# A change to a kernel

A Trainium2 kernel in Tile for eight cores. Each change is traced through the code before it is run; then its result is given, and at the end why.

## The inputs

From the reference program:

~~~python
kernel_name = 'mk_recurrent_d1_jaxref_r8_8102f9'
~~~

The reference program's inputs, by name, type and shape, before any split over the cores:

~~~text
L0_attn_x: bfloat16 [8, 1024, 128]
L0_attn_W_qk: bfloat16 [128, 1024]
L0_attn_b_qk: bfloat16 [1024]
L0_attn_W_v: bfloat16 [128, 512]
L0_attn_b_v: bfloat16 [512]
L0_attn_W_out: bfloat16 [512, 128]
L0_attn_b_out: bfloat16 [128]
L0_attn_ln_gamma: bfloat16 [128]
L0_attn_ln_beta: bfloat16 [128]
L0_ffn_Wg: bfloat16 [8, 128]
L0_ffn_W1: bfloat16 [8, 256, 128]
L0_ffn_b1: bfloat16 [8, 256]
L0_ffn_W2: bfloat16 [8, 256, 128]
L0_ffn_b2: bfloat16 [8, 256]
L0_ffn_W3: bfloat16 [8, 128, 256]
L0_ffn_b3: bfloat16 [8, 128]
~~~

## The kernel

This version passes the check below.

~~~python
from concourse import mybir
import concourse.bass as bass
BF = mybir.dt.bfloat16
F32 = mybir.dt.float32
U32 = mybir.dt.uint32
I32 = mybir.dt.int32
AF = mybir.ActivationFunctionType
ALU = mybir.AluOpType
AX = mybir.AxisListType
P = 128
NT = 8
H = 8
NE = 8
CAP = 384
NSLOT = NE * CAP
EPS = 1e-5
SHIFT = 40.0
RS2 = 2 ** -0.5
BURST = 25
def input_shard_spec():
    return {"L0_attn_x": (("core_a", "core_b", "hbm"), None, None)}
def kernel(tc, ins, outs):
    body(tc, ins, outs)
def body(tc, ins, outs):
    nc = tc.nc
    out = outs[0]
    x = ins["L0_attn_x"]
    V, A, G, T, SP = nc.vector, nc.scalar, nc.gpsimd, nc.tensor, nc.sync
    with tc.sbuf_pool(name="c", bufs=1) as c, tc.sbuf_pool(name="w", bufs=2) as w, \
            tc.tile_pool(name="dr", bufs=1, space=bass.MemoryType.DRAM) as dr, \
            tc.psum_pool(name="ps_s", bufs=2) as ps_s, tc.psum_pool(name="ps_o", bufs=2) as ps_o, \
            tc.psum_pool(name="ps_m", bufs=2) as ps_m:
        y_t = {}
        def mt(shape, dt, name):
            while len(lag) >= (1 if y_t else 2):
                lag.pop(0)()
            return ps_m.tile(shape, dt, name=name, tag="m")
        bad = c.tile([1, 1], I32, name="bad")
        region = tc.manual_schedule()
        region.__enter__()
        x_sb = c.tile([P, NT, P], BF, name="x_sb")
        xv = x[0, :, :].rearrange("(p t) d -> p t d", p=P)
        SP.dma_start(out=x_sb[:, 0:4, :], in_=xv[:, 0:4, :])
        SP.dma_start(out=x_sb[:, 4:8, :], in_=xv[:, 4:8, :])
        wqk = c.tile([P, 1024], BF, name="wqk")
        SP.dma_start(out=wqk[:], in_=ins["L0_attn_W_qk"][:, :])
        wg_n = c.tile([NE, P], BF, name="wg_n")
        SP.dma_start(out=wg_n[:], in_=ins["L0_ffn_Wg"][:, :])
        bqk = c.tile([4, 256], BF, name="bqk")
        SP.dma_start(out=bqk[:], in_=ins["L0_attn_b_qk"][:].rearrange("(c f) -> c f", c=4))
        wv = c.tile([P, 512], BF, name="wv")
        SP.dma_start(out=wv[:], in_=ins["L0_attn_W_v"][:, :])
        A.preload_act_table(AF.Sqrt)
        ident = c.tile([P, P], BF, name="ident")
        G.memset(ident[:], 0.0)
        G.affine_select(out=ident[:], in_=ident[:], pattern=[[-1, P]], compare_op=ALU.not_equal,
                        fill=1.0, base=0, channel_multiplier=1)
        zer = c.tile([P, 3 * P], BF, name="zer")
        V.memset(zer[:], 0.0)
        epst = c.tile([P, 1], F32, name="epst")
        V.memset(epst[:], EPS)
        xg_d = dr.tile([NSLOT, P], BF, name="xg_d")
        eo_d = dr.tile([NSLOT, P], BF, name="eo_d")
        SP.dma_start(out=xg_d[:, :].rearrange("(p a r) h -> p a (r h)", p=P, a=8),
                     in_=zer[:].unsqueeze(1).to_broadcast([P, 8, 3 * P]))
        w1T = c.tile([P, 1, 2048], BF, name="w1T")
        w2T = c.tile([P, 1, 2048], BF, name="w2T")
        w3T = c.tile([P, 2, 1024], BF, name="w3T")
        SP.dma_start_transpose(out=w1T[:], in_=ins["L0_ffn_W1"][:, :, :].rearrange("e f h -> (e f) h"))
        SP.dma_start_transpose(out=w2T[:], in_=ins["L0_ffn_W2"][:, :, :].rearrange("e f h -> (e f) h"))
        b1n = c.tile([NE, 256], BF, name="b1n")
        SP.dma_start(out=b1n[:], in_=ins["L0_ffn_b1"][:, :])
        b2n = c.tile([NE, 256], BF, name="b2n")
        SP.dma_start(out=b2n[:], in_=ins["L0_ffn_b2"][:, :])
        wo = c.tile([P, 4, P], BF, name="wo")
        SP.dma_start(out=wo[:], in_=ins["L0_attn_W_out"][:, :].rearrange("(c p) h -> p c h", p=P))
        SP.dma_start_transpose(out=w3T[:], in_=ins["L0_ffn_W3"][:, :, :].rearrange("e h f -> (e h) f"))
        bvn = c.tile([4, P], BF, name="bvn")
        SP.dma_start(out=bvn[:], in_=ins["L0_attn_b_v"][:].rearrange("(c f) -> c f", c=4))
        bo = c.tile([1, P], BF, name="bo")
        SP.dma_start(out=bo[:], in_=ins["L0_attn_b_out"][:].rearrange("(o h) -> o h", o=1))
        bet = c.tile([P, P], BF, name="bet")
        SP.dma_start(out=bet[:], in_=ins["L0_attn_ln_beta"][:].rearrange("(o h) -> o h", o=1).broadcast_to([P, P]))
        b3b = c.tile([P, NE * P], BF, name="b3b")
        SP.dma_start(out=b3b[:], in_=ins["L0_ffn_b3"][:, :].rearrange("(o e) h -> o (e h)", o=1).broadcast_to([P, NE * P]))
        gam = c.tile([P, P], BF, name="gam")
        SP.dma_start(out=gam[:], in_=ins["L0_attn_ln_gamma"][:].rearrange("(o h) -> o h", o=1).broadcast_to([P, P]))
        iotaE = c.tile([P, 2, NT, NE], U32, name="iotaE")
        G.iota(iotaE[:], pattern=[[0, 2 * NT], [1, NE]], base=0, channel_multiplier=0)
        eC = c.tile([P, NT, NE], F32, name="eC")
        G.iota(eC[:], pattern=[[0, NT], [CAP, NE]], base=0, channel_multiplier=0, allow_small_or_imprecise_dtypes=True)
        onesP = c.tile([P, P], BF, name="onesP")
        G.memset(onesP[:], 1.0)
        lst = c.tile([P, P], BF, name="lst")
        G.affine_select(out=lst[:], in_=onesP[:], pattern=[[1, P]], compare_op=ALU.is_gt,
                        fill=0.0, base=0, channel_multiplier=-1)
        st = c.tile([P, NT, 3], F32, name="st")
        rstd = c.tile([P, NT], F32, name="rstd")
        xn = c.tile([P, NT, P], BF, name="xn")
        xnT = c.tile([P, NT * P], BF, name="xnT")
        xT = c.tile([P, NT * P], BF, name="xT")
        def stats(pr):
            V.bn_stats(out=st[:, 2 * pr:2 * pr + 2, :].rearrange("p a b -> p (a b)"),
                       in_=x_sb[:, 2 * pr:2 * pr + 2, :].rearrange("p t d -> p d t"))
        sd = c.tile([P, NT], F32, name="sd")
        def sdev(hf):
            sl = slice(4 * hf, 4 * hf + 4)
            A.activation(out=sd[:, sl], in_=st[:, sl, 2], func=AF.Sqrt, bias=epst[:], scale=1.0 / P)
        def recip(hf):
            sl = slice(4 * hf, 4 * hf + 4)
            V.reciprocal(out=rstd[:, sl], in_=sd[:, sl])
        units_on = []
        def warm(n, cols=384):
            ps = mt([P, 1, 512], F32, "wm") if units_on else ps_s.tile([P, 2, 512], F32, name="s", tag="s")
            for _ in range(n):
                T.matmul(ps[:, 0, 0:cols], zer[:, 0:P], zer[:, 0:cols], start=True, stop=True)
        def norm_x(eng, t):
            eng.tensor_scalar(out=xn[:, t, :], in0=x_sb[:, t, :], scalar1=st[:, t, 1:2], scalar2=rstd[:, t:t + 1],
                              op0=ALU.subtract, op1=ALU.mult)
        lag = []
        hold = [False]
        def evict_later(f):
            if hold[0]:
                lag.append(f)
            else:
                f()
        def flush():
            while lag:
                lag.pop(0)()
        def trans(dst, srcs, name, evict):
            n = len(srcs)
            tp = mt([P, 512], BF, name)
            for i, s in enumerate(srcs):
                T.transpose(tp[:, i * P:(i + 1) * P], s, ident[:])
            evict_later(lambda: V.tensor_copy(out=dst, in_=tp[:, 0:n * P]))
        qT = [c.tile([P, 1024], BF, name=f"qT{i}") for i in range(4)]
        kT = [c.tile([P, 1024], BF, name=f"kT{i}") for i in range(4)]
        vA = c.tile([P, NT, H, 65], BF, name="vA")
        wqk_v = wqk[:].rearrange("p (c f j) -> p c f j", c=4, j=2)
        bqf = c.tile([P, 2, 4], F32, name="bqf")
        def proj(i, j, hf, eng="v"):
            ps = mt([P, 512], F32, "pj")
            T.matmul(ps[:], wqk_v[:, i, :, j], xnT[:, hf * 512:(hf + 1) * 512], start=True, stop=True)
            dst = (qT if j == 0 else kT)[i][:, hf * 512:(hf + 1) * 512]
            evict_later(lambda: V.tensor_scalar(out=dst, in0=ps[:], scalar1=bqf[:, j, i:i + 1], scalar2=None, op0=ALU.add))
        def proj_v(t):
            ps = mt([P, 512], F32, "pv_")
            T.matmul(ps[:], xnT[:, t * P:(t + 1) * P], wv[:], start=True, stop=True)
            evict_later(lambda: V.tensor_copy(out=vA[:, t, :, 0:64], in_=ps[:].rearrange("p (h d) -> p h d", h=H)))
        units = []
        blks = []
        for (i, t0, nt) in [(0, 0, 4), (0, 4, 4), (1, 0, 4), (1, 4, 4), (2, 0, 4), (3, 0, 4), (2, 4, 2), (3, 4, 2),
                            (2, 6, 2), (3, 6, 2)]:
            kpu = 4 // nt
            b = len(blks)
            blks.append((i, t0, nt, len(units), 8 // kpu))
            for u in range(8 // kpu):
                units.append((i, t0, nt, [u * kpu + k for k in range(kpu)], b, u))
        NU = len(units)
        s_tiles, p_tiles = {}, {}
        emitted = set()
        def S(u):
            emitted.add(u)
            i, t0, nt, kts, b, _ = units[u]
            Q = nt * P
            s = ps_s.tile([P, 2, 512], F32, name="s", tag="s")
            for k, kt in enumerate(kts):
                for a in range(2):
                    T.matmul(s[:, a, k * Q:(k + 1) * Q], kT[i][a * 64:(a + 1) * 64, kt * P:(kt + 1) * P],
                             qT[i][a * 64:(a + 1) * 64, t0 * P:(t0 + nt) * P], start=True, stop=True)
            s_tiles[u] = s
        def E(u):
            pt = w.tile([P, 2, 512], BF, name="pt", tag="pt", bufs=14)
            A.activation(out=pt[:], in_=s_tiles.pop(u)[:], func=AF.Exp, scale=0.125, bias=-SHIFT)
            p_tiles[u] = pt
        o_tiles = {}
        oT = [c.tile([P, 1024], BF, name=f"oT{i}") for i in range(4)]
        rcall = c.tile([P, 2, 4, NT], F32, name="rcall")
        def PV(u):
            i, t0, nt, kts, b, k0 = units[u]
            Q = nt * P
            one = nt <= 2
            if b not in o_tiles:
                o_tiles[b] = [ps_o.tile([P, 512], F32, name="o", tag="o") for _ in range(1 if one else 2)]
            pt = p_tiles.pop(u)
            for a in range(2):
                o = o_tiles[b][0 if one else a]
                for k, kt in enumerate(kts):
                    for j in range(nt):
                        off = ((a * nt + j) if one else j) * 65
                        T.matmul(o[:, off:off + 65], pt[:, a, k * Q + j * P:k * Q + (j + 1) * P], vA[:, kt, 2 * i + a, :],
                                 start=(kt == 0 and j == 0 and (a == 0 or not one)), stop=(kt == NT - 1 and j == nt - 1 and (a == 1 or not one)))
        on_t = {}
        def onorm(b):
            i, t0, nt, _, _ = blks[b]
            on = w.tile([P, nt, 2, 64], BF, name="on", tag="on")
            ob = o_tiles.pop(b)
            na = 2 // len(ob)
            for n, o in enumerate(ob):
                ov = o[:, 0:na * nt * 65].rearrange("p (a j d) -> p a j d", a=na, j=nt)
                rc = rcall[:, n * na:(n + 1) * na, i, t0:t0 + nt]
                V.reciprocal(out=rc, in_=ov[:, :, :, 64])
                V.tensor_tensor(out=on[:, :, n * na:(n + 1) * na, :].rearrange("p j a d -> p a j d"), in0=ov[:, :, :, 0:64],
                                in1=rc.unsqueeze(3).to_broadcast([P, na, nt, 64]), op=ALU.mult)
            on_t[b] = on
        def otrans(b):
            i, t0, nt, _, _ = blks[b]
            on = on_t.pop(b)
            trans(oT[i][:, t0 * P:(t0 + nt) * P], [on[:, j, :, :].rearrange("p a d -> p (a d)") for j in range(nt)], "tpo", "v")
        wgT = c.tile([P, 2 * NE], BF, name="wgT")
        slot = c.tile([P, 2, NT], U32, name="slot")
        w12 = c.tile([P, 2, NT], F32, name="w12")
        gt = {}
        def g_wg(part):
            if part == 0:
                gt["sm"] = c.tile([NE, 1], F32, name="wgs")
                V.tensor_reduce(out=gt["sm"][:], in_=wg_n[:], op=ALU.add, axis=AX.X)
            elif part == 1:
                gt["nm"] = c.tile([NE, 1], F32, name="wgm")
                V.tensor_scalar(out=gt["nm"][:], in0=gt["sm"][:], scalar1=1.0 / P, scalar2=None, op0=ALU.mult)
            else:
                nm = gt["nm"]
                hl = c.tile([NE, 2, P], BF, name="wghl")
                V.tensor_scalar(out=hl[:, 0, :], in0=wg_n[:], scalar1=nm[:], scalar2=None, op0=ALU.subtract)
                V.scalar_tensor_tensor(out=hl[:, 1, :], in0=wg_n[:], scalar=nm[:], in1=hl[:, 0, :], op0=ALU.subtract, op1=ALU.subtract)
                gt["hl"] = hl
        def biasT():
            tp = mt([P, 512], BF, "tpg")
            bv = bqk[:].rearrange("c (f j) -> c f j", j=2)
            for j in range(2):
                T.transpose(tp[:, 4 * j:4 * j + 4], bv[:, :, j], ident[0:4, 0:4])
            V.tensor_copy(out=bqf[:], in_=tp[:, 0:8].rearrange("p (j c) -> p j c", j=2))
        def g_wgT():
            tp = mt([P, 512], BF, "tpg")
            for j in range(2):
                T.transpose(tp[:, 8 * j:8 + 8 * j], gt["hl"][:, j, :], ident[0:8, 0:8])
            V.tensor_copy(out=wgT[:], in_=tp[:, 0:16])
        def g_logits():
            lp = mt([P, NT, NE], F32, "lp")
            for t in range(NT):
                for j in range(2):
                    T.matmul(lp[:, t, :], xT[:, t * P:(t + 1) * P], wgT[:, j * NE:(j + 1) * NE], start=(j == 0), stop=(j == 1))
            lg = c.tile([P, NT, NE], F32, name="lg")
            V.tensor_copy(out=lg[:], in_=lp[:])
            gt["lg"] = lg
        def g_top():
            m8 = c.tile([P, NT, 8], F32, name="m8")
            for t in range(NT):
                V.max(out=m8[:, t, :], in_=gt["lg"][:, t, :])
            gt["m8"] = m8
        def g_idx():
            i8 = c.tile([P, NT, 8], U32, name="i8")
            gt["i8"] = i8
            for t in range(NT):
                V.max_index(out=i8[:, t, :], in_max=gt["m8"][:, t, :], in_values=gt["lg"][:, t, :])
        def g_mask():
            mk = c.tile([P, 2, NT, NE], BF, name="mk")
            V.tensor_tensor(out=mk[:], in0=iotaE[:], op=ALU.is_equal,
                            in1=gt["i8"][:, :, 0:2].rearrange("p t k -> p k t").unsqueeze(3).to_broadcast([P, 2, NT, NE]))
            gt["mk"] = mk
        def g_sum():
            mk = gt["mk"]
            M = c.tile([P, NT, NE], BF, name="M")
            V.tensor_tensor(out=M[:], in0=mk[:, 0, :, :], in1=mk[:, 1, :, :], op=ALU.add)
            gt["M"] = M
        def g_pos():
            M = gt["M"]
            pp = mt([P, NT, NE], F32, "pp")
            T.matmul(pp[:, :, :], lst[:], M[:, :, :], start=True, stop=False)
            for dd in range(1, NT):
                T.matmul(pp[:, dd:NT, :], onesP[:], M[:, 0:NT - dd, :], start=False, stop=(dd == NT - 1))
            posC = c.tile([P, NT, NE], F32, name="posC")
            V.tensor_tensor(out=posC[:], in0=pp[:], in1=eC[:], op=ALU.add)
            gt["posC"] = posC
        def g_slot1():
            ms = c.tile([P, 2, NT, NE], F32, name="ms")
            V.tensor_tensor(out=ms[:], in0=gt["posC"][:].unsqueeze(1).to_broadcast([P, 2, NT, NE]), in1=gt["mk"][:], op=ALU.mult)
            gt["ms"] = ms
        def g_slot2():
            slf = c.tile([P, 2, NT], F32, name="slf")
            V.tensor_reduce(out=slf[:], in_=gt["ms"][:], op=ALU.add, axis=AX.X)
            V.tensor_copy(out=slot[:], in_=slf[:])
        def pop1():
            if lag:
                lag.pop(0)()
        scat = []
        def g_scatter():
            for t in range(NT):
                for k in range(2):
                    ins_ = G.indirect_dma_start(out=xg_d[:, :], out_offset=bass.IndirectOffsetOnAxis(ap=slot[:, k, t:t + 1], axis=0),
                                                in_=xn[:, t, :], in_offset=None, oob_is_err=False)
                    if scat:
                        tc.declare_no_dep(ins_.ins, group="scat", reason="scatters write disjoint rows")
                    ins_ = ins_.ins
                    tc.add_to_no_dep_group("scat", ins_)
                    scat.append(ins_)
        gd = c.tile([P, NT], F32, name="gd")
        gw = c.tile([P, NT], F32, name="gw")
        def g_w1():
            V.tensor_tensor(out=gd[:], in0=gt["m8"][:, :, 0], in1=gt["m8"][:, :, 1], op=ALU.subtract)
            V.tensor_tensor(out=gd[:], in0=gd[:], in1=rstd[:], op=ALU.mult)
        def g_w2():
            A.activation(out=gw[:], in_=gd[:], func=AF.Tanh, scale=0.5)
        okt = c.tile([P, 2], F32, name="okt")
        def check_counts():
            pm = w.tile([P, NT, NE], F32, name="pm")
            mx = w.tile([P, 1], F32, name="pmx")
            V.tensor_tensor(out=pm[:], in0=gt["posC"][:], in1=eC[:], op=ALU.subtract)
            V.tensor_tensor(out=pm[:], in0=pm[:], in1=gt["M"][:], op=ALU.mult)
            V.tensor_reduce(out=mx[:], in_=pm[:].rearrange("p t e -> p (t e)"), op=ALU.max, axis=AX.X)
            V.tensor_scalar(out=okt[:, 0:1], in0=mx[:], scalar1=CAP - 0.5, scalar2=None, op0=ALU.is_lt)
        okr = c.tile([P, 8 * NT], F32, name="okr")
        def check_sums(part):
            rc = rcall[:].rearrange("p a i t -> p (a i t)")
            if part == 0:
                V.tensor_scalar(out=okr[:], in0=rc, scalar1=1e25, scalar2=okt[:, 0:1], op0=ALU.is_le, op1=ALU.mult)
            elif part == 1:
                V.scalar_tensor_tensor(out=okr[:], in0=rc, scalar=1e-30, in1=okr[:], op0=ALU.is_ge, op1=ALU.mult)
            else:
                V.tensor_reduce(out=gt["r", 6][:, 2 * P:2 * P + 1], in_=okr[:], op=ALU.min, axis=AX.X)
        def g_weights():
            for k in range(2):
                V.tensor_scalar(out=w12[:, k, :], in0=gw[:], scalar1=0.5 - k, scalar2=0.5, op0=ALU.mult, op1=ALU.add)
        bT = c.tile([P, 2, 2, NE], F32, name="bT")
        cst = c.tile([P, P], BF, name="cst")
        G.memset(cst[:], 0.0)
        xgT = c.tile([P, NE, CAP], BF, name="xgT")
        sg, hTs = {}, {}
        def consts():
            tp = mt([P, 512], BF, "tpc")
            for k, bn in enumerate((b1n, b2n)):
                bv = bn[:].rearrange("e (c f) -> e f c", c=2)
                for cc in range(2):
                    o = (k * 2 + cc) * 8
                    T.transpose(tp[:, o:o + 8], bv[:, :, cc], ident[0:8, 0:8])
            T.transpose(tp[:, 32:36], bvn[:], ident[0:4, 0:4])
            V.tensor_copy(out=bT[:].rearrange("p k c e -> p (k c e)"), in_=tp[:, 0:32])
            bvb = c.tile([P, 4], BF, name="bvb")
            V.tensor_copy(out=bvb[:], in_=tp[:, 32:36])
            gt["bvb"] = bvb
        def consts2():
            cp = mt([1, P], F32, "cp")
            for i in range(4):
                T.matmul(cp[:], gt["bvb"][:, i:i + 1], wo[:, i, :], start=(i == 0), stop=False)
            T.matmul(cp[:], onesP[0:1, 0:1], bo[:], start=False, stop=True)
            V.tensor_copy(out=cst[0:1, :], in_=cp[:])
        def xload():
            for q in range(4):
                ld = SP.dma_start_transpose(out=xgT[:, 2 * q:2 * q + 2, :].rearrange("p a b -> p (a b)").unsqueeze(1),
                                            in_=xg_d[2 * q * CAP:(2 * q + 2) * CAP, :])
                for si in scat:
                    tc.add_manual_dep(ld.ins, si.name,
                                      mybir.DependencyInfo(mybir.DependencyClass.Sync, mybir.DependencyReason.DATA), reason="all scattered rows")
        def silu(e):
            g = ps_s.tile([P, 2, 512], F32, name="s", tag="s")
            sg[e] = w.tile([P, 2, CAP], BF, name="sg", tag="sg", bufs=8)
            for fc in range(2):
                T.matmul(g[:, fc, 0:CAP], w1T[:, 0, (2 * e + fc) * P:(2 * e + fc + 1) * P], xgT[:, e, :], start=True, stop=True)
            for fc in range(2):
                A.activation(out=sg[e][:, fc, :], in_=g[:, fc, 0:CAP], func=AF.Silu, bias=bT[:, 0, fc, e:e + 1], scale=1.0)
        def vpair(e):
            hT = hTs[e] = w.tile([P, 2, CAP], BF, name="hT", tag="hT", bufs=8)
            for fc in range(2):
                v = mt([P, CAP], F32, "v")[:]
                n = 2 * e + fc
                T.matmul(v, w2T[:, 0, n * P:(n + 1) * P], xgT[:, e, :], start=True, stop=True)
                V.scalar_tensor_tensor(out=hT[:, fc, :], in0=v, scalar=bT[:, 1, fc, e:e + 1], in1=sg[e][:, fc, :], op0=ALU.add, op1=ALU.mult)
        def eout(e):
            flush()
            eo = mt([P, 3, P], F32, "eo")
            for j in range(3):
                for fc in range(2):
                    T.matmul(eo[:, j, :], hTs[e][:, fc, j * P:(j + 1) * P], w3T[:, fc, e * P:(e + 1) * P], start=(fc == 0), stop=(fc == 1))
            eos = w.tile([P, 3, P], BF, name="eos", tag="eos", bufs=3)
            V.tensor_tensor(out=eos[:], in0=eo[:], in1=b3b[:, e * P:(e + 1) * P].unsqueeze(1).to_broadcast([P, 3, P]), op=ALU.add)
            SP.dma_start(out=eo_d[e * CAP:(e + 1) * CAP, :].rearrange("(j p) h -> p j h", p=P), in_=eos[:])
        G2 = c.tile([P, NT, P], F32, name="G2")
        U2 = c.tile([P, NT, P], F32, name="U2")
        bx = c.tile([P, NT, P], F32, name="bx")
        eg = c.tile([P, NT, 2, P], BF, name="eg")
        mo = c.tile([P, NT, P], F32, name="mo")
        def gather():
            for t in range(NT):
                for k in range(2):
                    G.indirect_dma_start(out=eg[:, t, k, :], out_offset=None, in_=eo_d[:, :],
                                         in_offset=bass.IndirectOffsetOnAxis(ap=slot[:, k, t:t + 1], axis=0), oob_is_err=False)
        def comb_ops(t):
            return [lambda: V.tensor_scalar(out=mo[:, t, :], in0=eg[:, t, 0, :], scalar1=w12[:, 0, t:t + 1], scalar2=None, op0=ALU.mult),
                    lambda: V.scalar_tensor_tensor(out=mo[:, t, :], in0=eg[:, t, 1, :], scalar=w12[:, 1, t:t + 1], in1=mo[:, t, :],
                                                   op0=ALU.mult, op1=ALU.add)]
        def comb(t):
            for f in comb_ops(t):
                f()
        def weave(a, b):
            while a or b:
                if a:
                    a.pop(0)()
                if b:
                    b.pop(0)()
        gamc = c.tile([P, P], F32, name="gamc")
        gth = c.tile([P, NT, P], F32, name="gth")
        gz = c.tile([P, NT, P], F32, name="gz")
        def z0(t0, nt):
            sl = slice(t0, t0 + nt)
            A.activation(out=gth[:, sl, :], in_=mo[:, sl, :], func=AF.Tanh, scale=0.5)
        def z2(t0, nt):
            sl = slice(t0, t0 + nt)
            V.scalar_tensor_tensor(out=gz[:, sl, :], in0=gth[:, sl, :], scalar=1.0, in1=mo[:, sl, :], op0=ALU.add, op1=ALU.mult)
        def z3(t0, nt, eng):
            sl = slice(t0, t0 + nt)
            eng.tensor_tensor(out=U2[:, sl, :], in0=gz[:, sl, :], in1=bx[:, sl, :], op=ALU.mult)
        def z4(t0, nt, eng):
            sl = slice(t0, t0 + nt)
            eng.tensor_tensor(out=G2[:, sl, :], in0=gz[:, sl, :], in1=gamc[:].unsqueeze(1).to_broadcast([P, nt, P]), op=ALU.mult)
        def z5(t0, nt, eng):
            sl = slice(t0, t0 + nt)
            eng.tensor_tensor(out=U2[:, sl, :], in0=U2[:, sl, :], in1=x_sb[:, sl, :], op=ALU.add)
        def ymm(t0, nt, j, pairs=range(4)):
            if t0 not in y_t:
                y_t[t0] = mt([P, nt, P], F32, "y")
            y = y_t[t0]
            sl = slice((t0 + j) * P, (t0 + j + 1) * P)
            if 0 in pairs:
                T.matmul(y[:, j, :], onesP[:], cst[:], start=(j == 0), stop=False)
            for i in pairs:
                T.matmul(y[:, j, :], oT[i][:, sl], wo[:, i, :], start=False, stop=(i == 3 and j == nt - 1))
        def ostat(t0, nt):
            y = y_t[t0]
            if ("o", t0) not in gt:
                gt["o", t0] = (c.tile([P, nt, 3], F32, name=f"st2_{t0}"), c.tile([P, nt], F32, name=f"rs2_{t0}"))
            st2, rs2 = gt["o", t0]
            if nt == 1:
                s6 = c.tile([P, 6], F32, name=f"s6_{t0}")
                V.bn_stats(out=s6[:], in_=y[:, 0, :])
                V.bn_aggr(out=st2[:, 0, 1:3], in_=s6[:])
            else:
                for j in range(0, nt, 2):
                    V.bn_stats(out=st2[:, j:j + 2, :].rearrange("p a b -> p (a b)"), in_=y[:, j:j + 2, :].rearrange("p t d -> p d t"))
        def newton_ops(t0, nt, eng):
            st2, y = gt["o", t0]
            if ("nw", t0) not in gt:
                gt["nw", t0] = (c.tile([P, nt], F32, name=f"ve2_{t0}"), c.tile([P, nt], F32, name=f"nwa_{t0}"))
            v, a = gt["nw", t0]
            ops = [lambda: eng.tensor_scalar(out=v[:], in0=st2[:, :, 2], scalar1=1.0 / P, scalar2=EPS, op0=ALU.mult, op1=ALU.add),
                   lambda: eng.tensor_scalar(out=y[:].bitcast(I32), in0=v[:].bitcast(I32), scalar1=-0.5, scalar2=1597463007.0,
                                             op0=ALU.mult, op1=ALU.add)]
            for _ in range(2):
                ops += [lambda: eng.tensor_tensor(out=a[:], in0=y[:], in1=y[:], op=ALU.mult),
                        lambda: eng.tensor_tensor(out=a[:], in0=a[:], in1=v[:], op=ALU.mult),
                        lambda: eng.tensor_scalar(out=a[:], in0=a[:], scalar1=-0.5, scalar2=1.5, op0=ALU.mult, op1=ALU.add),
                        lambda: eng.tensor_tensor(out=y[:], in0=y[:], in1=a[:], op=ALU.mult)]
            return ops
        def onewton(t0, nt, eng):
            weave(newton_ops(t0, nt, eng), [])
        def osqrt(t0):
            st2, rs2 = gt["o", t0]
            A.activation(out=rs2[:], in_=st2[:, :, 2], func=AF.Sqrt, bias=epst[:], scale=1.0 / P)
        def orecip(t0):
            rs2 = gt["o", t0][1]
            V.reciprocal(out=rs2[:], in_=rs2[:])
        tmps = {}
        def make_res(t0, nt):
            if ("r", t0) not in gt:
                gt["pad", t0] = 2 if t0 == 6 else 0
                gt["r", t0] = c.tile([P, nt * P + gt["pad", t0]], BF, name=f"res{t0}")
                if gt["pad", t0]:
                    G.memset(gt["r", t0][:, nt * P:], 0.0)
        def otmp(t0, j):
            if (t0, j) not in tmps:
                tmps[t0, j] = tmp = w.tile([P, P], F32, name="tmp", tag="tmp", bufs=4)
                V.scalar_tensor_tensor(out=tmp[:], in0=y_t[t0][:, j, :], scalar=gt["o", t0][0][:, j, 1:2], in1=G2[:, t0 + j, :], op0=ALU.subtract, op1=ALU.mult)
        def ofin(t0, nt, j):
            st2, rs2 = gt["o", t0]
            make_res(t0, nt)
            res = gt["r", t0]
            otmp(t0, j)
            tmp = tmps.pop((t0, j))
            V.scalar_tensor_tensor(out=res[:, j * P:(j + 1) * P], in0=tmp[:], scalar=rs2[:, j:j + 1], in1=U2[:, t0 + j, :], op0=ALU.mult, op1=ALU.add)
            if j == nt - 1:
                y_t.pop(t0)
        def osend(t0, nt):
            res = gt["r", t0]
            if ("e", t0) not in gt:
                gt["e", t0] = c.tile([P, 8, nt * P + gt["pad", t0]], BF, name=f"every{t0}")
            every = gt["e", t0]
            with tc.collective(replica_groups=[list(range(8))], shared_outs=[every[:]], sems=1) as cc:
                (recv,) = cc.sems
                inc = cc.remote_dma_broadcast_einops(every[:], res[:], remote_sem=recv, repeat="R p f -> S p R f")
                cc.wait_inc(recv, inc, acquire=[every[:]])
        def ostore(t0, nt):
            SP.dma_start(out=out[:, :, :].rearrange("r (p t) h -> p r (t h)", p=P)[:, :, t0 * P:(t0 + nt) * P], in_=gt["e", t0][:, :, 0:nt * P])
        outblk = [(0, 4), (4, 2), (6, 2)]
        def slow():
            for t in range(NT):
                for i in range(4):
                    on = w.tile([P, 2, 64], BF, name="fon", tag="fon")
                    for a in range(2):
                        r = slice(a * 64, (a + 1) * 64)
                        s = ps_s.tile([P, 2, 512], F32, name="s", tag="s")
                        for k in range(2):
                            T.matmul(s[:, k, :], qT[i][r, t * P:(t + 1) * P], kT[i][r, k * 512:(k + 1) * 512], start=True, stop=True)
                        nb = w.tile([P, 1], F32, name="fnb", tag="fnb")
                        V.tensor_reduce(out=nb[:], in_=s[:].rearrange("p a b -> p (a b)"), op=ALU.max, axis=AX.X)
                        V.tensor_scalar(out=nb[:], in0=nb[:], scalar1=-0.125, scalar2=None, op0=ALU.mult)
                        pe = w.tile([P, 2, 512], BF, name="pt", tag="pt", bufs=14)
                        A.activation(out=pe[:], in_=s[:], func=AF.Exp, scale=0.125, bias=nb[:])
                        tp = ps_o.tile([P, 1024], BF, name="o", tag="o")
                        for k in range(NT):
                            T.transpose(tp[:, k * P:(k + 1) * P], pe[:].rearrange("p a b -> p (a b)")[:, k * P:(k + 1) * P], ident[:])
                        pT = w.tile([P, 2, 512], BF, name="pt", tag="pt", bufs=14)
                        pv = pT[:].rearrange("p a b -> p (a b)")
                        V.tensor_copy(out=pv, in_=tp[:])
                        o = mt([P, 65], F32, "fo")
                        for k in range(NT):
                            T.matmul(o[:], pv[:, k * P:(k + 1) * P], vA[:, k, 2 * i + a, :], start=(k == 0), stop=(k == NT - 1))
                        rc = w.tile([P, 1], F32, name="frc", tag="frc")
                        V.reciprocal(out=rc[:], in_=o[:, 64:65])
                        V.tensor_scalar(out=on[:, a, :], in0=o[:, 0:64], scalar1=rc[:], scalar2=None, op0=ALU.mult)
                    tq = mt([P, 512], BF, "ftp")
                    T.transpose(tq[:, 0:P], on[:].rearrange("p a d -> p (a d)"), ident[:])
                    V.tensor_copy(out=oT[i][:, t * P:(t + 1) * P], in_=tq[:, 0:P])
            cb = gz[:].rearrange("p t h -> p (t h)")[:, 0:2 * NT * NE].rearrange("p (k t e) -> p k t e", k=2, t=NT)
            for k in range(2):
                V.tensor_tensor(out=cb[:, k, :, :], in0=gt["mk"][:, k, :, :], in1=w12[:, k, :].unsqueeze(2).to_broadcast([P, NT, NE]), op=ALU.mult)
            V.tensor_tensor(out=cb[:, 0, :, :], in0=cb[:, 0, :, :], in1=cb[:, 1, :, :], op=ALU.add)
            V.memset(mo[:], 0.0)
            for e in range(NE):
                for hf in range(2):
                    sl = slice(hf * 512, (hf + 1) * 512)
                    g = ps_s.tile([P, 2, 512], F32, name="s", tag="s")
                    ge = w.tile([P, 2, 512], BF, name="pt", tag="pt", bufs=14)
                    h = w.tile([P, 2, 512], BF, name="pt", tag="pt", bufs=14)
                    for fc in range(2):
                        n = slice((2 * e + fc) * P, (2 * e + fc + 1) * P)
                        T.matmul(g[:, fc, :], w1T[:, 0, n], xnT[:, sl], start=True, stop=True)
                        A.activation(out=ge[:, fc, :], in_=g[:, fc, :], func=AF.Silu, bias=bT[:, 0, fc, e:e + 1], scale=1.0)
                        v = mt([P, 512], F32, "fv")
                        T.matmul(v[:], w2T[:, 0, n], xnT[:, sl], start=True, stop=True)
                        V.scalar_tensor_tensor(out=h[:, fc, :], in0=v[:], scalar=bT[:, 1, fc, e:e + 1], in1=ge[:, fc, :], op0=ALU.add, op1=ALU.mult)
                    for j in range(4):
                        t = hf * 4 + j
                        eo = mt([P, P], F32, "feo")
                        for fc in range(2):
                            T.matmul(eo[:], h[:, fc, j * P:(j + 1) * P], w3T[:, fc, e * P:(e + 1) * P], start=(fc == 0), stop=(fc == 1))
                        tm = w.tile([P, P], F32, name="ftm", tag="ftm")
                        V.tensor_tensor(out=tm[:], in0=eo[:], in1=b3b[:, e * P:(e + 1) * P], op=ALU.add)
                        V.scalar_tensor_tensor(out=mo[:, t, :], in0=tm[:], scalar=cb[:, 0, t, e:e + 1], in1=mo[:, t, :], op0=ALU.mult, op1=ALU.add)
            z0(0, NT)
            z2(0, NT)
            for z in (z3, z4, z5):
                z(0, NT, V)
            for (t0, nt) in outblk:
                for j in range(nt):
                    ymm(t0, nt, j)
                ostat(t0, nt)
                onewton(t0, nt, V)
                for j in range(nt):
                    ofin(t0, nt, j)
                osend(t0, nt)
                ostore(t0, nt)
        def fast():
            xs = [x_sb[:, t, :] for t in range(NT)]
            xns = [xn[:, t, :] for t in range(NT)]
            warm(6)
            raw = [ps_o.tile([P, 1024], BF, name="o", tag="o") for _ in range(2)]
            for t in range(4):
                T.transpose(raw[0][:, t * P:(t + 1) * P], xs[t], ident[:])
            stats(0)
            stats(1)
            sdev(0)
            A.activation(out=xT[:, 0:512], in_=raw[0][:, 0:512], func=AF.Copy)
            warm(3, 256)
            for t in range(4, 8):
                T.transpose(raw[1][:, (t - 4) * P:(t - 3) * P], xs[t], ident[:])
            warm(2, 256)
            stats(2)
            recip(0)
            stats(3)
            sdev(1)
            A.preload_act_table(AF.Exp)
            norm_x(G, 3)
            for t in range(3):
                norm_x(V, t)
            recip(1)
            norm_x(G, 7)
            norm_x(G, 6)
            tpn = mt([P, 512], BF, "tpn")
            for t in range(4):
                T.transpose(tpn[:, t * P:(t + 1) * P], xns[t], ident[:])
            V.tensor_copy(out=xnT[:, 0:512], in_=tpn[:])
            biasT()
            warm(4, 256)
            g_wg(0)
            norm_x(V, 4)
            g_wg(1)
            kq = [ps_s.tile([P, 2, 512], F32, name="s", tag="s") for _ in range(2)]
            T.matmul(kq[0][:, 0, 0:P], wqk_v[:, 0, :, 1], xnT[:, 0:P], start=True, stop=True)
            q0 = mt([P, 512], F32, "pj")
            T.matmul(q0[:, 0:256], wqk_v[:, 0, :, 0], xnT[:, 0:256], start=True, stop=True)
            T.matmul(kq[1][:, 0, 0:256], wqk_v[:, 0, :, 0], xnT[:, 256:512], start=True, stop=True)
            A.activation(out=kT[0][:, 0:P], in_=kq[0][:, 0, 0:P], func=AF.Identity, bias=bqf[:, 1, 0:1], scale=1.0)
            A.activation(out=qT[0][:, 256:512], in_=kq[1][:, 0, 0:256], func=AF.Identity, bias=bqf[:, 0, 0:1], scale=1.0)
            V.tensor_scalar(out=qT[0][:, 0:256], in0=q0[:, 0:256], scalar1=bqf[:, 0, 0:1], scalar2=None, op0=ALU.add)
            A.activation(out=xT[:, 512:1024], in_=raw[1][:, 0:512], func=AF.Copy)
            kr = mt([P, 384], F32, "pj")
            T.matmul(kr[:], wqk_v[:, 0, :, 1], xnT[:, P:512], start=True, stop=True)
            V.tensor_scalar(out=kT[0][:, P:512], in0=kr[:], scalar1=bqf[:, 1, 0:1], scalar2=None, op0=ALU.add)
            S(0)
            norm_x(V, 5)
            tpn = mt([P, 512], BF, "tpn")
            for t in range(4, 8):
                T.transpose(tpn[:, (t - 4) * P:(t - 3) * P], xns[t], ident[:])
            V.tensor_copy(out=xnT[:, 512:1024], in_=tpn[:])
            g_wg(2)
            g_wgT()
            G.memset(vA[:, :, :, 64:65], 1.0)
            F = {}
            units_on.append(1)
            def at(u, *fs):
                F.setdefault(u, []).extend(fs)
            at(0, lambda: proj(0, 1, 1), lambda: warm(3, 256))
            at(1, g_logits, lambda: warm(3, 256))
            at(2, lambda: proj_v(0), g_top, g_idx)
            at(3, g_mask, lambda: proj_v(1), g_sum)
            at(4, g_pos, pop1, g_slot1, lambda: proj_v(2), pop1, g_slot2, g_scatter)
            at(5, lambda: proj(0, 0, 1))
            for k in range(5):
                at(6 + k, lambda k=k: proj_v(3 + k))
            at(11, lambda: proj(1, 1, 0))
            at(12, lambda: proj(1, 0, 0))
            at(14, g_w1, consts)
            at(16, g_w2)
            at(19, g_weights)
            at(17, lambda: proj(1, 1, 1))
            at(20, lambda: proj(1, 0, 1))
            at(20, xload)
            def burst():
                for e in range(NE):
                    silu(e)
                    if e == NE - 1:
                        S(BURST + 1)
                    if e >= 1:
                        vpair(e - 1)
                S(BURST + 2)
                vpair(NE - 1)
                eout(0)
                eout(1)
                return [lambda e=e: eout(e) for e in range(2, NE)]
            at(22, lambda: proj(2, 1, 0))
            at(24, lambda: proj(2, 0, 0))
            at(33, lambda: proj(2, 1, 1))
            at(34, consts2)
            at(35, lambda: proj(3, 1, 0))
            at(37, lambda: proj(3, 0, 0))
            at(41, lambda: proj(3, 1, 1))
            at(44, lambda: proj(2, 0, 1))
            at(48, lambda: proj(3, 0, 1))
            at(36, check_counts)
            at(30, lambda: G.tensor_tensor(out=bx[:], in0=xn[:], in1=bet[:].unsqueeze(1).to_broadcast([P, NT, P]), op=ALU.add),
               lambda: G.tensor_scalar(out=bx[:], in0=bx[:], scalar1=0.5 * RS2, scalar2=None, op0=ALU.mult),
               lambda: G.tensor_scalar(out=gamc[:], in0=gam[:], scalar1=0.5 * RS2, scalar2=None, op0=ALU.mult))
            at(33, gather)
            for t in range(4):
                at(43 + t, lambda t=t: comb(t))
                at(50 + t, lambda t=t: comb(4 + t))
            at(47, lambda: z0(0, 4))
            at(48, lambda: z2(0, 4))
            at(49, lambda: z4(0, 4, V))
            at(51, lambda: z3(0, 4, V))
            at(52, lambda: z5(0, 4, G))
            at(54, lambda: z0(4, 2))
            at(55, lambda: z0(6, 2))
            at(54, lambda: z2(4, 2))
            at(55, lambda: [f(4, 2, G) for f in (z3, z4, z5)])
            at(58, lambda: z2(6, 2))
            at(60, lambda: [f(6, 2, G) for f in (z3, z4, z5)])
            pvs = {}
            for b, (i, t0, nt, u0, n) in enumerate(blks):
                for k in range(n):
                    if b < 6:
                        s_ = [[6, 7, 8, 9, 10, 11, 12, 13], [15, 15, 16, 16, 17, 18, 19, 20],
                              [22, 22, 23, 23, 24, 24, 25, 25], [29, 30, 31, 32, 33, 34, 35, 35],
                              [37, 38, 38, 39, 39, 40, 40, 41], [43, 43, 44, 44, 45, 46, 47, 48]][b][k]
                    elif b == len(blks) - 1:
                        s_ = u0 + k + 1
                    else:
                        s_ = u0 + k + 1
                    s_ = max(s_, u0 + k + 1)
                    pvs.setdefault(s_, []).append(u0 + k)
                last = s_
                if b < len(blks) - 1:
                    at(last, lambda b=b: onorm(b))
                    at(last + 2, lambda b=b: otrans(b))
            for j in range(4):
                at(49 + j // 2, lambda j=j: ymm(0, 4, j, range(3)))
                at(51, lambda j=j: ymm(0, 4, j, range(3, 4)))
                at(55 + j, lambda j=j: ofin(0, 4, j))
            at(53, lambda: ostat(0, 4), lambda: onewton(0, 4, G))
            at(58, lambda: osend(0, 4))
            at(61, lambda: ostore(0, 4))
            at(58, lambda: ymm(4, 2, 0, range(3)))
            at(59, lambda: ymm(4, 2, 0, range(3, 4)), lambda: ymm(4, 2, 1), lambda: ostat(4, 2), lambda: onewton(4, 2, V))
            at(61, lambda: ofin(4, 2, 0), lambda: ofin(4, 2, 1), lambda: osend(4, 2))
            seq = []
            for u in range(NU):
                if u + 1 < NU and u + 1 not in emitted and u != BURST:
                    S(u + 1)
                E(u)
                for v in pvs.get(u, []):
                    PV(v)
                hold[0] = u < 58
                flush()
                for f in F.get(u, []):
                    f()
                if u == BURST:
                    flush()
                    hold[0] = False
                    seq = burst()
                elif seq:
                    seq.pop(0)()
            A.preload_act_table(AF.Sqrt)
            for v in pvs.get(NU, []):
                PV(v)
            for j in range(2):
                ymm(6, 2, j, range(3))
            onorm(len(blks) - 1)
            check_sums(0)
            check_sums(1)
            otrans(len(blks) - 1)
            make_res(6, 2)
            check_sums(2)
            for j in range(2):
                ymm(6, 2, j, range(3, 4))
            ostat(6, 2)
            osqrt(6)
            otmp(6, 0)
            otmp(6, 1)
            orecip(6)
            ofin(6, 2, 0)
            ofin(6, 2, 1)
            osend(6, 2)
            ostore(4, 2)
            ostore(6, 2)
            okm = c.tile([P, 1], BF, name="okm")
            V.tensor_reduce(out=okm[:], in_=gt["e", 6][:, :, 2 * P], op=ALU.min, axis=AX.X)
            fp = mt([1, 1], F32, "fp")
            T.matmul(fp[:], okm[:], onesP[:, 0:1], start=True, stop=True)
            V.tensor_scalar(out=bad[:], in0=fp[:], scalar1=P - 0.5, scalar2=None, op0=ALU.is_lt)
        fast()
        region.__exit__(None, None, None)
        flag = nc.values_load(bad[0:1, 0:1], min_val=0, max_val=1)
        with tc.If(flag != 0):
            slow()
~~~

## The check

Each version is built for the chip and then run in the instruction-level simulator with its race detector on. The run must end, and the outputs must be finite and agree with the reference within bounds. A version can fail by a data race, a semaphore race, a deadlock, NaN or inf, wrong values, a read of memory that it has not written, or a refusal by the build. The simulator fills memory that was never written with NaN and refuses most reads of bytes that still belong to an earlier tile. Tile gives a tile its slot at its first write; tiles of one tag take their slots in the order in which the code first writes them, while other ready work may be reordered; a deadlock over slots is found when the kernel is built.

## Change 1, to the kernel above

~~~diff
--- before.py
+++ after.py
@@ -590,9 +590,8 @@
             V.tensor_copy(out=xnT[:, 0:512], in_=tpn[:])
             biasT()
             warm(4, 256)
-            g_wg(0)
             norm_x(V, 4)
-            g_wg(1)
+            norm_x(V, 5)
             kq = [ps_s.tile([P, 2, 512], F32, name="s", tag="s") for _ in range(2)]
             T.matmul(kq[0][:, 0, 0:P], wqk_v[:, 0, :, 1], xnT[:, 0:P], start=True, stop=True)
             q0 = mt([P, 512], F32, "pj")
@@ -606,28 +605,28 @@
             T.matmul(kr[:], wqk_v[:, 0, :, 1], xnT[:, P:512], start=True, stop=True)
             V.tensor_scalar(out=kT[0][:, P:512], in0=kr[:], scalar1=bqf[:, 1, 0:1], scalar2=None, op0=ALU.add)
             S(0)
-            norm_x(V, 5)
             tpn = mt([P, 512], BF, "tpn")
             for t in range(4, 8):
                 T.transpose(tpn[:, (t - 4) * P:(t - 3) * P], xns[t], ident[:])
             V.tensor_copy(out=xnT[:, 512:1024], in_=tpn[:])
-            g_wg(2)
-            g_wgT()
+            for part in range(3):
+                g_wg(part)
             G.memset(vA[:, :, :, 64:65], 1.0)
             F = {}
             units_on.append(1)
             def at(u, *fs):
                 F.setdefault(u, []).extend(fs)
-            at(0, lambda: proj(0, 1, 1), lambda: warm(3, 256))
+            at(0, lambda: proj(0, 1, 1), g_wgT, lambda: warm(2, 256))
             at(1, g_logits, lambda: warm(3, 256))
             at(2, lambda: proj_v(0), g_top, g_idx)
             at(3, g_mask, lambda: proj_v(1), g_sum)
-            at(4, g_pos, pop1, g_slot1, lambda: proj_v(2), pop1, g_slot2, g_scatter)
-            at(5, lambda: proj(0, 0, 1))
+            at(4, g_pos, pop1, g_slot1, g_slot2, g_scatter)
+            at(5, lambda: proj_v(2))
+            at(6, lambda: proj(0, 0, 1))
             for k in range(5):
-                at(6 + k, lambda k=k: proj_v(3 + k))
-            at(11, lambda: proj(1, 1, 0))
-            at(12, lambda: proj(1, 0, 0))
+                at(7 + k, lambda k=k: proj_v(3 + k))
+            at(12, lambda: proj(1, 1, 0))
+            at(13, lambda: proj(1, 0, 0))
             at(14, g_w1, consts)
             at(16, g_w2)
             at(19, g_weights)
@@ -662,24 +661,20 @@
             at(33, gather)
             for t in range(4):
                 at(43 + t, lambda t=t: comb(t))
-                at(50 + t, lambda t=t: comb(4 + t))
+                at(48 + t, lambda t=t: comb(4 + t))
             at(47, lambda: z0(0, 4))
             at(48, lambda: z2(0, 4))
-            at(49, lambda: z4(0, 4, V))
-            at(51, lambda: z3(0, 4, V))
-            at(52, lambda: z5(0, 4, G))
-            at(54, lambda: z0(4, 2))
-            at(55, lambda: z0(6, 2))
-            at(54, lambda: z2(4, 2))
-            at(55, lambda: [f(4, 2, G) for f in (z3, z4, z5)])
-            at(58, lambda: z2(6, 2))
-            at(60, lambda: [f(6, 2, G) for f in (z3, z4, z5)])
+            at(50, lambda: [f(0, 4, G) for f in (z4, z3, z5)])
+            at(51, lambda: z0(4, 2))
+            at(52, lambda: ostat(0, 4), lambda: weave(newton_ops(0, 4, V), [lambda: z2(4, 2)]),
+               lambda: [f(4, 2, G) for f in (z3, z4, z5)], lambda: z0(6, 2))
+            at(54, lambda: z2(6, 2), lambda: [f(6, 2, G) for f in (z3, z4, z5)])
             pvs = {}
             for b, (i, t0, nt, u0, n) in enumerate(blks):
                 for k in range(n):
                     if b < 6:
-                        s_ = [[6, 7, 8, 9, 10, 11, 12, 13], [15, 15, 16, 16, 17, 18, 19, 20],
-                              [22, 22, 23, 23, 24, 24, 25, 25], [29, 30, 31, 32, 33, 34, 35, 35],
+                        s_ = [[7, 8, 9, 10, 11, 12, 13, 13], [15, 15, 16, 16, 17, 17, 18, 19],
+                              [20, 21, 22, 22, 23, 23, 24, 24], [29, 30, 31, 32, 33, 34, 35, 35],
                               [37, 38, 38, 39, 39, 40, 40, 41], [43, 43, 44, 44, 45, 46, 47, 48]][b][k]
                     elif b == len(blks) - 1:
                         s_ = u0 + k + 1
@@ -690,17 +685,18 @@
                 last = s_
                 if b < len(blks) - 1:
                     at(last, lambda b=b: onorm(b))
-                    at(last + 2, lambda b=b: otrans(b))
+                    at(last + (2 if b < 6 else 1), lambda b=b: otrans(b))
             for j in range(4):
                 at(49 + j // 2, lambda j=j: ymm(0, 4, j, range(3)))
                 at(51, lambda j=j: ymm(0, 4, j, range(3, 4)))
-                at(55 + j, lambda j=j: ofin(0, 4, j))
-            at(53, lambda: ostat(0, 4), lambda: onewton(0, 4, G))
-            at(58, lambda: osend(0, 4))
+                at(53 + j, lambda j=j: ofin(0, 4, j))
+            at(56, lambda: osend(0, 4))
             at(61, lambda: ostore(0, 4))
-            at(58, lambda: ymm(4, 2, 0, range(3)))
-            at(59, lambda: ymm(4, 2, 0, range(3, 4)), lambda: ymm(4, 2, 1), lambda: ostat(4, 2), lambda: onewton(4, 2, V))
-            at(61, lambda: ofin(4, 2, 0), lambda: ofin(4, 2, 1), lambda: osend(4, 2))
+            for j in range(2):
+                at(57, lambda j=j: ymm(4, 2, j, range(3)))
+                at(59, lambda j=j: ymm(4, 2, j, range(3, 4)))
+            at(59, lambda: ostat(4, 2), lambda: onewton(4, 2, V))
+            at(60, lambda: ofin(4, 2, 0), lambda: ofin(4, 2, 1), lambda: osend(4, 2))
             seq = []
             for u in range(NU):
                 if u + 1 < NU and u + 1 not in emitted and u != BURST:
~~~

### Trace

1. The diff in order.
   - `g_wg(0)` and `g_wg(1)` move after the second `xnT` copy, joining part 2. With part 2 they touch `wg_n`, `wgs`, `wgm` and `wghl`.
   - `norm_x(V, 5)` moves up, next to `norm_x(V, 4)`. It touches `x_sb`, `st`, `rstd` and `xn`.
   - `g_wgT` moves into unit 0 between `proj(0, 1, 1)` and a warm that shrinks from 3 to 2 matmuls. This is PSUM tag "m".
   - `proj_v(2)` moves from unit 4 to 5, and one `pop1` goes. `proj(0, 0, 1)` moves from 5 to 6, `proj_v(3..7)` from 6..10 to 7..11, `proj(1, 1, 0)` to 12 and `proj(1, 0, 0)` to 13. They touch `vA`, `qT`, `kT`, tag "m" and `lag`.
   - `comb(4 + t)` moves to 48..51, and the `z` steps and the first `ostat` and Newton move earlier. They touch `mo`, `gth`, `gz`, `U2`, `G2`.
   - The `PV` tables change for blocks 0, 1 and 2. They touch tags "o" and "pt".
   - `otrans` moves to `last + 1` for `b >= 6`. `ofin(0, ...)` moves to 53..56, `osend(0, 4)` to 56, and the `y` of block 4 to 57..60.

2. The main loop sets the emission order. The units run `S(u + 1)`, then `E(u)`, then the `PV`s of the unit, then `hold[0] = u < 58`, `flush()`, and only then the entries of `F[u]`. The code sits in `tc.manual_schedule()`. A projection listed at unit m puts its matmul there, but its eviction goes through `evict_later`. With `hold[0]` true that is `lag.append(f)`. The write to the destination is therefore emitted at the flush of unit m + 1, after that unit's `S(m + 2)` and `PV`s, unless `mt` or `pop1` forces it out sooner.

3. First moved read: does `norm_x(V, 5)` have its operands at its new place? `stats(2)`, `stats(3)`, `sdev(1)` and `recip(1)` all precede it. It closes on `recip(1)`, which writes `rstd[:, 4:8]`.

4. The gate weights: parts 0 to 2 of `g_wg` run in sequence, each making the dictionary entry that the next reads, before the unit loop. `g_wgT` in unit 0 reads `gt["hl"]` after that, and `g_logits` in unit 1 reads `wgT` after its copy. Names and order hold.

5. Could unit 0 run out of "m" slots? Three tiles are now taken: "pj" (eviction in `lag`), "tpg" (copied out at once), "wm". `lag` has length 1, so `mt` pops nothing. The pool has 2 slots; "pj" keeps one and "tpg" frees the other after its `tensor_copy`. The passing code already cycles several tiles through one slot while `y` keeps the other: `y_t[0]` was alive over 49..58, with `otrans` at 50 and 54. Slots come from the free ones, so "wm" takes the slot of "tpg".

6. `vA` by hand against the new block 0 list [7, 8, 9, 10, 11, 12, 13, 13]. `proj_v(0)` at 2 is evicted by the flush of 3, and `PV(0)` runs at 7. `proj_v(2)` at 5 is evicted at 6, and `PV(2)` runs at 9. `proj_v(3)` at 7 is evicted at 8, and `PV(3)` runs at 10. `proj_v(7)` at 11 is evicted at 12, and `PV(7)` runs at 13. Every write precedes its read.

7. Next, the query of block 1. `blks[0]` holds units 0..7, so unit 8 is `(0, 4, 4)` with key tile 0. `S(8)` reads `qT[i][a * 64:(a + 1) * 64, t0 * P:(t0 + nt) * P]`, which is `qT[0]` columns 512..1023. Who writes them? Before the loop, the `V.tensor_scalar` writes `qT[0][:, 0:256]` and the activation writes `qT[0][:, 256:512]`. Columns 512..1023 have one writer in `fast()`: the eviction of `proj(0, 0, 1)`, with `hf=1`.

8. When does that eviction come?
   - Before the change, `proj(0, 0, 1)` is at 5 and is flushed at 6. `S(8)` is emitted at the top of unit 7, after the write.
   - After the change, `at(6, lambda: proj(0, 0, 1))`. Unit 6 flushes first, then `proj` calls `mt` with an empty `lag`, issues its matmul and appends its eviction.
   - Unit 6 has no other entry: the loop `at(7 + k, ...)` starts at 7. No second `mt` and no `pop1` follows. `lag` leaves unit 6 with one entry.
   - Unit 7 begins: `u + 1 = 8`, 8 is not in `emitted`, and `u != BURST` since `BURST` is 25. `S(8)` is emitted now. It allocates from `ps_s`, not through `mt`, so it pops nothing. `E(7)` and `PV(0)` follow, and only then `flush()` writes `qT[0][:, 512:1024]`.

9. Could something close that gap? Dependencies are tracked from the order of the code: the late write is ordered after the earlier read, and that orders the pair the wrong way round. The `c` pool has `bufs=1` and `qT0` is its own tile, so no earlier tile left values there. Both matmuls of `S(8)` (rows 0..63 and 64..127) stream 512 columns of which none has been written. The simulator fills such bytes with NaN. The read happens on every schedule. It is not an unordered access, so not a race.

10. Does the same happen to the neighbours? `proj(1, 0, 0)` at 13 is flushed at 14, and `S(16)` comes at unit 15. `proj(1, 1, 0)` at 12 is flushed at 13. `proj(0, 1, 1)` at 0 is flushed at 1, and `S(4)` comes at unit 3. Only `qT[0]`'s second half falls one unit short.

11. Tag "o": block 0 ends at 13 with `onorm(0)`; block 1 takes its two tiles at 15 and ends at 19 with `onorm(1)`; block 2 starts at 20. Each pair of slots is freed in an earlier unit. Tag "pt" has 14 slots. At `E(7)` eight are live, at `E(13)` 14 are made and 6 consumed, and at `E(15)` 16 made and 8 consumed, so it stays near 8.

12. The tail. `comb(4..7)` at 48..51 precedes `z0(4, 2)` at 51 and `z0(6, 2)` at 52, whose `mo` rows 6 and 7 are done at 50 and 51. `ymm(0, 4, j, range(3, 4))` at 51 needs block 5, transposed at 50 and evicted by the flush of 51. `ostat(0, 4)` at 52 follows that matmul, and `ofin` over 53..56 follows Newton. `y_t.pop(0)` at 56 precedes `y` of block 4 at 57. For that one, block 7 ends at 56, is transposed at 57 and evicted at 58, before pair 3 at 59. These hold.

13. Weighing: one fault, certain and early. `S(8)` in unit 7 consumes `qT[0][:, 512:1024]` before its only write is emitted. Non-finite scores reaching the exponential would be the consequence; the never-written read comes first. The forecast is a failure by a read of unwritten memory, with NaN as the runner-up label for the same cause.

Verdict before the run: it reads memory that it has not written, or goes out of bounds (chance of passing: 3 in 100).

### Result

The version read memory that it had not written, or went out of bounds.

~~~text
concourse.bass_interp.WorkerFailure: Worker process crashed during simulation: 1 (exit code 1), 2 (exit code 1), 3 (exit code 1), 4 (exit code 1), 5 (exit code 1), 6 (exit code 1), 7 (exit code 1), 8 (exit code 1)
Worker 1 raised RuntimeError: Attempt to read data for sbuf tensor qT0_174 (id: 36) accessed memory that's uninitialized
(The other workers' errors are in this exception's `raised`, and on stderr.)
~~~

## Trying a fix

Steps 7 to 9 found this fault: the unread-before-write bytes of `qT0_174`, reported by Worker 1, are `qT[0][:, 512:1024]`, which `S(8)` reads. Exchanging `proj_v(2)` and `proj(0, 0, 1)` supplies the eviction in unit 6 and keeps one deferred eviction in each of units 5 and 6.

~~~diff
--- before.py
+++ after.py
@@ -622,6 +622,6 @@
             at(3, g_mask, lambda: proj_v(1), g_sum)
             at(4, g_pos, pop1, g_slot1, g_slot2, g_scatter)
-            at(5, lambda: proj_v(2))
-            at(6, lambda: proj(0, 0, 1))
+            at(5, lambda: proj(0, 0, 1))
+            at(6, lambda: proj_v(2))
             for k in range(5):
                 at(7 + k, lambda k=k: proj_v(3 + k))
~~~

The query eviction is now emitted by the flush of unit 6, before `S(8)` in unit 7. The new cost falls on `proj_v(2)`: its eviction comes in unit 7, while `PV(2)` runs in unit 9. Each unit still holds one pending "m" tile. The remaining risk is a fault hidden by the early stop, in the tail; recounting it finds none. Chance of passing: 90 in 100.

The patched version passed the check.

The pass confirms that the exchange cures the fault in simulation (the patched version was not run on a chip). It gives up the move of `proj(0, 0, 1)` to 6; a `pop1` after it there is another place to mend, untested. "unread-before-write bytes" should say bytes read before their write. "Each unit still holds one pending "m" tile" is false: units 1 and 4 defer none.

## Why change 1 failed

The deciding rule comes from the code: a deferred eviction counts as a write where it is emitted, and a unit whose `S(u + 1)` is not left to the burst, unit 7 among them, emits it before its `flush()`. The kernel before the change had the projection at 5, so the flush of unit 6 protected the read.

On a chip (not run) the matmuls would take whatever bytes stood in SBUF, so key tile 0's scores for query tiles 4 to 7 of that head pair would be wrong. The range test in `check_sums` would not reliably catch this.

The trace in hindsight. The forecast of the trace was right, and steps 7 and 8 decided it.

Step 1 says that the `z` steps move earlier. That is false of three of them: `z4(0, 4, ...)` moves later, from 49 to 50, and `z0(0, 4)` and `z2(0, 4)` stay at 47 and 48. The step also leaves out that `z4` and `z3` of `(0, 4)` go from `V` to `G`, and the first Newton from `G` to `V`. None of this bears on the fault.

Step 11 has a false count: "so it stays near 8". Its own three points hold (8, 14 - 6 = 8, 16 - 8 = 8), but by the printed tables live "pt" tiles fall to 5 at `E(19)` (20 - 15) and 2 at `E(25)` (26 - 24). The 14 slots remain enough.

The patched version keeps the rest of the change, with `proj(0, 0, 1)` back at 5 and `proj_v(2)` at 6. That includes the three "m" tiles of unit 0 in step 5; the build of change 1 had already settled that doubt.

To carry over. When a scheduled projection whose eviction is deferred to the next unit's flush moves later, find its first consumer in emission order, counting `S(u + 1)` at the top of unit u, and check that the eviction, whether a flush, a `pop1` or an `mt` emits it, and not only the matmul, precedes that consumer.
